# A change to a kernel

A Trainium2 kernel in raw Bass. Each change is traced through the code before it is run; then its result is given, and at the end why.

## The inputs

From the reference program:

~~~python
kernel_name = 'mk_cond_seq_d2_seqx_r2_d6ee20'
~~~

The reference program's inputs, by name, type and shape:

~~~text
x: float32 [4, 1024, 512]
cond_1024: float32 [4, 512]
mask_BxSxSx11_ik0: int32 [4, 1024, 1024, 11]
L0_cond_W_self: float32 [512, 1024]
L0_cond_b_self: float32 [512]
L0_cond_w_bias: float32 [11]
L0_cond_b_bias: float32 []
L0_cond_Wq: float32 [2, 512, 512]
L0_cond_bq: float32 [2, 512]
L0_cond_Wk: float32 [2, 512, 512]
L0_cond_bk: float32 [2, 512]
L0_cond_Wout: float32 [2, 16, 32, 512]
L0_cond_bout: float32 [2, 512]
L1_cond_W_mod: float32 [512, 3072]
L1_cond_b_mod: float32 [3072]
L1_cond_W_qkv: float32 [512, 3072]
L1_cond_W_out: float32 [1024, 512]
L1_cond_b_out: float32 [512]
L1_cond_W1: float32 [512, 2048]
L1_cond_b1: float32 [2048]
L1_cond_W2: float32 [2048, 512]
L1_cond_b2: float32 [512]
~~~

## The kernel

This version passes the check below. Parts that the changes do not touch are left out, as marked.

~~~python
import numpy as np
import concourse.bass as bass
from concourse import mybir
from collections import namedtuple
from contextlib import ExitStack
F32, F32R, I32 = mybir.dt.float32, mybir.dt.float32r, mybir.dt.int32
ACT = mybir.ActivationFunctionType
ALU = mybir.AluOpType
AX = mybir.AxisListType
P = 128
B, S, F = 4, 1024, 512
KC = F // P
BT = S // P
GT = 512 // P
# ... lines 15 to 23 left out
PAIRS = H1 // 2
MLP = 2048
EPS = 1e-5
def ring(ctx, nc, name, n, shape, dt):
    return [ctx.enter_context(nc.sbuf_tensor(f"{name}{i}", shape, dt)) for i in range(n)]
def over_raw(ctx, nc, name, shape, top=False):
    if top:
        raw = ctx.enter_context(nc.sbuf_tensor(name + "_raw", shape, F32, side="right"))
        return raw, nc.alloc_sbuf_tensor_at(name + "_rest", shape, F32R, offset=nc.sbuf_top)
    raw = ctx.enter_context(nc.sbuf_tensor(name + "_raw", shape, F32))
# ... lines 34 to 57 left out
def high(o, first, last=None):
    return o.high[:, first:last or first + 1]
def rest(o, first, last=None):
    return taken(o.rest_a, o.rest_b, first, last or first + 1)
def raw(o, first, last=None):
# ... lines 63 to 77 left out
def sems(ctx, nc, prefix, names):
    handles = [nc.alloc_semaphore(prefix + "_" + n) for n in names.split()]
    def clear():
        numbers = sorted(h.num for h in handles)
        for low in [n for n in numbers if n - 1 not in numbers]:
            high = low
            while high in numbers:
                high += 1
            nc.gpsimd.sem_clear(range(low, high))
        for h in handles:
            nc.release_semaphore(h)
    ctx.callback(clear)
    return handles
# ... lines 91 to 108 left out
def table_rows(queue, b, c4, bd, cg, pn, tab_in):
    for part in range(2):
        for r, row in enumerate((b, B)):
            dst = c4[2 * part + r:2 * part + r + 1, :].bitcast(F32)
# ... lines 113 to 123 left out
def graph_tables(nc, block, chain, first, place, t, ident, mod_t, gates, gp, cg, pn):
    GC = B * 4 * M0
    NT = 4
# ... lines 127 to 138 left out
    with ExitStack() as ctx:
# ... lines 140 to 433 left out
        def _(dve):
# ... lines 435 to 473 left out
            for d in range(2):
                dve.wait_ge(cg_done, d + 1)
                dst = cgs[:].rearrange("r (b h d m) -> r h d b m", b=B, h=H0 // NT, d=2)
# ... lines 477 to 481 left out
            for n in range(8 * KC):
# ... lines 483 to 486 left out
                dst = slice(4 * (j % 4), 4 * (j % 4) + 4)
# ... lines 488 to 539 left out
def graph_attention(nc, block, chain, first, tables_end, t, ident, mod_t, gp, cg, pn, y, w, x_first, norm, y1, w2):
# ... lines 541 to 553 left out
    with ExitStack() as ctx:
# ... lines 555 to 565 left out
        st, mv, ve, half, rstd = norm
# ... lines 567 to 583 left out
        wqk_in, w2_in, w_scaled, w_sums, w_high, w_rest = sems(chain, nc, "graph", "wqk_in w2_in w_scaled w_sums w_high w_rest")
        (rows_in, half_set, stats_done, aggr_done, var_ready, rstd_ready, z_done, zt_done, xm_done, xb_sums, xb_high, xb_rest, y1_in) = sems(
            chain, nc, "graph", "rows_in half_set stats_done aggr_done var_ready rstd_ready z_done zt_done xm_done xb_sums xb_high xb_rest y1_in")
        y_out = sems(chain, nc, "graph", " ".join("y_out%d" % i for i in range(2)))
# ... lines 588 to 606 left out
        def _(sp):
            def store(k):
                sp.wait_ge(y_done, k + 1)
                sp.dma_start(y[k * P:(k + 1) * P, :], yo[k % 2][:]).then_inc(y_out[k % 2], 16)
# ... lines 611 to 666 left out
        def _(act):
# ... lines 668 to 694 left out
            def modulate(n):
                act.wait_ge(zt_done, n + 1)
                for c in range(KC):
                    dst = raw(x_first, (0, 3, 1, 2)[c // 2 * 2 + n // 2])[:, 0, c % 2, n % 2 * P:(n % 2 + 1) * P]
# ... lines 699 to 820 left out
        def _(dve):
# ... lines 822 to 833 left out
            def x_rest(k):
# ... lines 835 to 927 left out
def norm_statistics(dve, rows, stats, mean_var, var_eps, sem, base, var_ready, loaded=()):
# ... lines 929 to 940 left out
def projections(nc, block, chain, t, ident, mod_t, y, q_t, k_t, v_n, xs, pair0, place, base_operands, norm, graph):
    NG = B * S // 512
    NQ = NG * PAIRS // 2
    NV = NG * 2
# ... lines 945 to 948 left out
    st, mv, ve, half, rstd = norm
    with ExitStack() as ctx:
# ... lines 951 to 954 left out
        x_first, w_first, w2_raw, y1 = base_operands
# ... lines 956 to 977 left out
        p_a, p_b, p_d, p_e = pm
        PRODUCTS = ((0, 0, p_a, True), (5, 5, p_b, True), (4, 3, p_d, True), (6, 4, p_e, True),
                    (1, 1, p_a, False), (2, 2, p_d, False), (3, 6, p_e, False))
        m_done, copies, sums, stats_done, var_ready, rstd_ready, w3_in, wv_in, xs_out, pair_in, pair_rounded = sems(
# ... lines 982 to 984 left out
        out_done = [sems(chain, nc, "proj", " ".join("out%d%d" % (u, n) for n in range(4))) for u in range(2)]
        z_done, t_done, xm_done = graph.z_done, graph.zt_done, graph.xm_done
        w_sums, w_high, w_rest = graph.w_sums, graph.w_high, graph.w_rest
        x_sums, x_high, x_rest = graph.xb_sums, graph.xb_high, graph.xb_rest
# ... lines 989 to 995 left out
        def _(sp):
# ... lines 997 to 1018 left out
            def store(v, quad):
                src = slots[v % 2][quad]
                ab, half_ = quad // 2, quad % 2
                if v < NQ:
                    g, p = divmod(v, PAIRS // 2)
                    b, col = g // 2, g % 2 * 512 + half_ * 256
                    dst = (q_t, k_t)[ab][b * PAIRS + 2 * p:b * PAIRS + 2 * p + 2, :, col:col + 256].rearrange("a p n -> p a n")
                    src = src[:].rearrange("p (a n) -> p a n", n=256)
                else:
                    g, s = V_TILES[(v - NQ) // 2], (v - NQ) % 2
                    b, row = g // 2, g % 2 * 512 + half_ * 256 + s * P
                    dst = v_n[b * PAIRS + 4 * ab:b * PAIRS + 4 * ab + 4, row:row + P, :].rearrange("a p d -> p a d")
                    src = src[:].rearrange("p (a d) -> p a d", d=P)
                sp.dma_start(dst, src).then_inc(out_done[v % 2][quad], 16)
# ... lines 1033 to 1068 left out
        def _(act):
            def modulate(g, n):
                r = g * GT + n
                act.wait_ge(t_done, r + 1)
                for c in range(KC):
                    dst = raw(x[g % 2], (0, 3, 1, 2)[c // 2 * 2 + n // 2])[:, 0, c % 2, n % 2 * P:(n % 2 + 1) * P]
# ... lines 1075 to 1077 left out
            def high_w(p, m):
                act.wait_ge(w_sums, 4 * p + 4)
                act.copy(flat(w[p].high[:, GROUPS[m][0]:GROUPS[m][1]]), flat(raw(w[p], *GROUPS[m]))).then_inc(w_high, 1)
            def high_x(g, m):
                act.wait_ge(x_sums, 4 * g + 4)
                act.copy(flat(x[g % 2].high[:, GROUPS[m][0]:GROUPS[m][1]]), flat(raw(x[g % 2], *GROUPS[m]))).then_inc(x_high, 1)
# ... lines 1084 to 1200 left out
        def _(dve):
            def stats(g, n):
                if n == 0:
                    dve.wait_ge(y_in[(g + 1) % 2], 16 * (1 + (g - 1) // 2))
                dve.bn_stats(st[:, n, :], yt[g % 2][:, n, :]).then_inc(stats_done, 1)
# ... lines 1206 to 1214 left out
            def normed(g, n):
                r = g * GT + n
                if n == 0:
                    dve.wait_ge(rstd_ready, g)
                if n >= 2:
                    dve.wait_ge(t_done, r - 1)
                dve.tensor_scalar(z[n % 2][:], yt[g % 2][:, n, :], mv[:, n, 0:1], rstd[:, n:n + 1],
                                  ALU.subtract, ALU.mult).then_inc(z_done, 1)
            def rest_w(p, m):
                dve.wait_ge(w_high, 4 * p + m + 1)
                dve.tensor_tensor(flat(rest(w[p], *GROUPS[m])), flat(raw(w[p], *GROUPS[m])), flat(high(w[p], *GROUPS[m])),
                                  ALU.subtract).then_inc(w_rest, 1)
            def rest_x(g, m):
                o = x[g % 2]
                dve.wait_ge(x_high, 4 * g + m + 1)
                dve.tensor_tensor(flat(rest(o, *GROUPS[m])), flat(raw(o, *GROUPS[m])), flat(high(o, *GROUPS[m])),
                                  ALU.subtract).then_inc(x_rest, 1)
# ... lines 1232 to 1235 left out
            def w_sum(p, n):
                block_sum(dve, w[p], SUMS_W, n, w_sums, 4 * p)
            def x_sum(g, n):
                if n == 0:
                    dve.wait_ge(xm_done, GT * (g + 1))
                block_sum(dve, x[g % 2], SUMS_X, n, x_sums, 4 * g)
# ... lines 1242 to 1254 left out
            def beside(v, step):
                g, p = divmod(v, PAIRS // 2)
                at_ = (p, step)
# ... lines 1258 to 1353 left out
def attention(nc, block, chain, t, ident, q_t, k_t, v_n, pair0, inv, o_t, wo, wo_raw, o_first, o_first_raw, last_ot, last_rb):
    STEPS = 2 * (S // P)
    QB = 4
    NP = B * PAIRS
# ... lines 1358 to 1363 left out
    def more(i, k):
        return k < TS or not (isinstance(i, int) and i == LAST)
    with ExitStack() as ctx:
# ... lines 1367 to 1395 left out
        def _(sp):
# ... lines 1397 to 1418 left out
            def store(p, u):
                spread(p, u)
                sp.wait_ge(o_scaled, p + 1)
                sp.dma_start(o_t[bass.ds(p, 1), :, :].rearrange("a d n -> d (a n)"), ot[u][:]).then_inc(o_stored, 16)
                sp.wait_ge(o_stored, 16 * p + 16)
                sp.sem_inc(o_free, 1)
# ... lines 1425 to 1493 left out
        def _(act):
# ... lines 1495 to 1500 left out
            def empty(i, k):
                dst, src = moved(0, i, k, act)
# ... lines 1503 to 1575 left out
        def _(dve):
# ... lines 1577 to 1593 left out
            def empty(i, k):
                dst, src = moved(1, i, k, dve)
                dve.tensor_copy(dst, src).then_inc(t_out[1], 1)
            def pair_step(i, k):
                for j in (k, k + 1):
                    if more(i, j + 2):
# ... lines 1600 to 1607 left out
            dve.sem_inc(t_out[1], 2)
            dve.memset(ri[:], 0.0).then_inc(ri_clear, 1)
            dve.wait_ge(ri_clear, 1)
            maximum(0, 0)
            maximum(1, 1)
            for k in range(0, TS, 2):
# ... lines 1614 to 1620 stand in the diff
    NG = 2 * B
    NP = B * PAIRS
    BLOCKS = 4 * NP
    STEPS = 16 * NP
    RB = 7
# ... lines 1626 to 1628 left out
    with ExitStack() as ctx:
# ... lines 1630 to 1638 left out
        bias = ring(ctx, nc, "c_bias", 2, [P, F], F32)
        z = over(nc, "c_z", x_first.place, 0, [P, GT, F], F32)
        y1 = over(nc, "d_y1", base, 86016, [P, GT, F], F32)
        st, mv, ve, half, rstd = norm
        po = banks(ctx, nc, "c_po", RB)
# ... lines 1644 to 1651 stand in the diff
        @block.sync
        def _(sp):
            def load_o(g):
                b, hf = g // 2, g % 2
                sp.dma_start(ot[:], o_t[b * PAIRS:(b + 1) * PAIRS, :, hf * 512:(hf + 1) * 512].rearrange("c p n -> p c n")
# ... lines 1657 to 1672 left out
            sp.wait_ge(att.o_scaled, NP)
            sp.dma_start(o_t[NP - 1], last_ot[:]).then_inc(att.o_stored, 16)
            for g in range(NG):
# ... lines 1676 to 1694 left out
                else:
# ... lines 1696 to 1702 left out
                    for n in range(GT):
                        if n == GT - 1:
                            sp.wait_ge(m_done, NG * GT)
                            sp.wait_ge(w1_in, 64)
                            load_w(sp, t, w[2], 2, w1_in, "w1")
                        sp.wait_ge(y_done, g * GT + n + 1)
                        sp.dma_start(y2[(g * GT + n) * P:(g * GT + n + 1) * P, :], yt[hf][:, n, :]).then_inc(y_out[hf], 16)
                    sp.wait_ge(w1_in, 96)
                    load_w(sp, t, w[3], 3, w1_in, "w1")
        @block.gpsimd
        def _(pool):
            pool.memset(half[:], -0.5).then_inc(half_set, 1)
            for g in range(NG):
# ... lines 1716 to 1721 left out
                for n in range(GT):
                    pool.tensor_tensor(yt[hf][:, n, :], yt[hf][:, n, :], bias[u][:], ALU.add).then_inc(y_bias, 1)
                if g == STATS_AT:
                    pool.wait_ge(half_set, 1)
                    pool.wait_ge(var_ready, 1)
                    pool.tensor_tensor(rstd[:], ve[:], half[:], ALU.pow).then_inc(rstd_ready, 1)
# ... lines 1728 to 1733 stand in the diff
            act.wait_ge(att.o_out, BLOCKS + 2)
            act.dma_start(b1[:], t["b1"].rearrange("(k p) -> p k", p=P), allow_slow_non_contiguous=True).then_inc(b_in, 16)
            def round_o(g):
                act.wait_ge(o_in, 16 * g)
                if g >= 2:
                    act.wait_ge(m_done, (g - 1) * GT)
                for c in range(KO):
                    act.copy(oh[g % 2][:, c, :], ot[:, c, :]).then_inc(rounded, 1)
            def modulate(n):
                act.wait_ge(zt_done, n + 1)
                for c in range(KC):
                    dst = raw(x_first, (0, 3, 1, 2)[c // 2 * 2 + n // 2])[:, 0, c % 2, n % 2 * P:(n % 2 + 1) * P]
                    i = act.activation(dst, pt[:, c * P:(c + 1) * P], ACT.Identity,
                                       bias=mod_t[:, 0, 3 * KC + c:3 * KC + c + 1], scale=mod_t[:, 0, 4 * KC + c:4 * KC + c + 1])
                i.then_inc(xm_done, 1)
            for g in range(NG):
                if g + 1 < NG:
                    round_o(g + 1)
                if g in (3, NG - 1):
                    p = g // 4
                    act.wait_ge(w_sums, 4 * p + 4)
# ... lines 1755 to 1791 left out
        def _(dve):
# ... lines 1793 to 1796 left out
            def rest_w(p, m):
                dve.wait_ge(w_high, 4 * p + m + 1)
                dve.tensor_tensor(flat(rest(w[p], *GROUPS[m])), flat(raw(w[p], *GROUPS[m])), flat(high(w[p], *GROUPS[m])),
                                  ALU.subtract).then_inc(w_rest, 1)
            def beside(r):
                if r in (11, 28):
                    p = r // 28
                    dve.wait_ge(w1_in, 32 * p + 32)
                    for n in range(4):
                        block_sum(dve, w[p], SUMS_W, n, w_sums, 4 * p)
                if r == 18:
                    dve.wait_ge(xm_done, GT)
                    for n in range(4):
                        block_sum(dve, x_first, SUMS_X, n, x_sums, 0)
                if r in (20, 21):
                    rest_w(0, 2 * (r - 20))
                    rest_w(0, 2 * (r - 20) + 1)
                if r in (25, 26):
                    for m in (2 * (r - 25), 2 * (r - 25) + 1):
# ... lines 1816 to 1821 stand in the diff
            for g in range(NG):
                hf, u = g % 2, g // 2 % 2
                if g + 1 < NG:
                    split(g + 1)
                if g == STATS_AT:
                    dve.wait_ge(y_done, GT)
                    norm_statistics(dve, yt[0], st, mv, ve, stats_done, 0, var_ready)
                if hf == 0:
                    dve.wait_ge(g_in[u], 32 * (g // 4) + 32)
                for n in range(GT):
                    r = g * GT + n
                    dve.wait_ge(m_done, r + 1)
                    if r >= 2:
                        dve.wait_ge(y_done, r - 1)
                    dve.tensor_tensor(gated[n % 2][:], po[r % RB][:], gate[u][:], ALU.mult).then_inc(gated_done, 1)
                    if r == Z_AT:
                        dve.wait_ge(rstd_ready, 1)
                        for k in range(GT):
# ... lines 1840 to 1846 stand in the diff
    NV = NG * NP
    NB = NV * 7
    ORDER = (0, 5, 4, 6, 1, 2, 3)
    RING, LEAD = 14, 7
    st, mv, ve, half, rstd = norm
    with ExitStack() as ctx:
# ... lines 1853 to 1857 left out
        y1 = prev.y1
        places = [at("blocks%d" % u, 57344 + 14336 * u, [P, 7, 512]) for u in range(2)]
        yt = [y1, at("y_second", 57344, [P, GT, F])]
        kept, total, second, third = [at(name, 65536 + 2048 * n, [P, 512]) for n, name in enumerate(("kept", "total", "second", "third"))]
        gated = [at("gated%d" % n, 73728 + 2048 * n, [P, 512]) for n in range(2)]
        gate = [at("gate%d" % n, 77824 + 2048 * n, [P, F]) for n in range(2)]
        bias = [at("bias%d" % n, 81920 + 2048 * n, [P, F]) for n in range(2)]
        pt = banks(ctx, nc, "d_pt", 2)
# ... lines 1866 to 1875 stand in the diff
        r_in = sems(chain, nc, "mlp", "r_in0 r_in1 r_in2 r_in3")
        y_in = sems(chain, nc, "mlp", "y_in0 y_in1")
        g_in = sems(chain, nc, "mlp", "g_in0 g_in1")
        y_out = sems(chain, nc, "mlp", "y_out0 y_out1")
        z_done, t_done, xm_done = prev.z_done, prev.zt_done, prev.xm_done
        w_sums, w_high, w_rest = prev.w_sums, prev.w_high, prev.w_rest
        x_sums, x_high, x_rest = prev.x_sums, prev.x_high, prev.x_rest
        w1_in, y1_in = prev.w1_in, prev.y1_in
        def free(engine, v, kind):
            if v >= 2:
                engine.wait_ge(out_done[v % 2][kind], 32 * (v // 2))
        def ring_place(n):
            return x[n % RING // 7], n % 7
        def block_of(n):
# ... lines 1890 to 1903 stand in the diff
                    sp.wait_ge(w2_in, 64 * p)
                rows = t["w2"].rearrange("(k p) f -> p k f", p=P)
                for i, (k, c) in enumerate(((0, 0), (1, 0), (1, 1), (0, 1))):
                    k0 = k * MLP // P // 2 + 2 * p
                    sp.dma_start(raw(w[p], i)[:, 0], rows[:, k0:k0 + 2, c * 256:(c + 1) * 256]).then_inc(w2_in, 16)
            def load_block(n):
                v, i = block_of(n)
                if n % 28 == 0:
                    for u in range(2):
                        for kind in range(2):
                            sp.wait_ge(out_done[u][kind], 32 * 2 * (n // 28 + 1))
                if n >= RING:
                    sp.wait_ge(n_done, n - RING + 1)
                if n >= 4:
                    sp.wait_ge(r_in[n % 4], 16 * (n // 4))
                o, r = ring_place(n)
                sp.dma_start(flat(raw(o, r)), gq[v][:, i, :]).then_inc(r_in[n % 4], 16)
# ... lines 1921 to 1924 left out
            def load_rows(g):
                sp.dma_start(yt[g % 2][:], y2[g * 512:(g + 1) * 512, :].rearrange("(a p) f -> p a f", p=P)).then_inc(y_in[g % 2], 16)
            def store_rows(g):
                sp.wait_ge(y_done, 4 * g + 4)
                sp.dma_start(out[g * 512:(g + 1) * 512, :].rearrange("(a p) f -> p a f", p=P), yt[g % 2][:]).then_inc(y_out[g % 2], 16)
            for n in range(2):
                sp.wait_ge(prev.y_out[n], 16 * (B - n) + 16 * GT * n)
            for v in range(NV):
                g, p = divmod(v, NP)
                if p == 2 and g + 2 < NG:
                    sp.wait_ge(z_done, GT * (g + 2))
# ... lines 1936 to 1950 stand in the diff
                    for u in range(2):
                        for kind in range(2):
                            sp.wait_ge(out_done[u][kind], 32 * NV // 2)
                    load_gate(0)
                    load_rows(1)
                    load_gate(1)
                g, k = divmod(n, 28)
                if k == 27 and g >= 1:
                    store_rows(g - 1)
                    if g + 1 < NG:
                        sp.wait_ge(y_out[(g - 1) % 2], 16 * ((g - 1) // 2 + 1))
                        load_rows(g + 1)
                        if g % 2 == 0 and g // 2 + 1 < B:
                            load_gate(g // 2 + 1)
            g = NG - 1
            for hf in range(2):
                sp.wait_ge(y_done, 4 * g + 3 + hf)
                for n in (2 * hf, 2 * hf + 1):
                    sp.dma_start(out[(g * GT + n) * P:(g * GT + n + 1) * P, :], yt[g % 2][:, n, :]).then_inc(y_out[g % 2], 16)
            sp.wait_ge(y_out[0], 16 * B)
            sp.wait_ge(y_out[1], 16 * (B - 1) + 64)
        @block.gpsimd
        def _(pool):
            def rstds(g):
                pool.wait_ge(var_ready, g)
# ... lines 1976 to 1982 stand in the diff
                    if n == 0:
                        pool.wait_ge(gelu_done, 4 * v + 3)
                    else:
                        pool.wait_ge(s_sums, 4 * v + n)
                    if n == 2:
                        pool.wait_ge(gelu_done, 4 * v + 4)
                    pool.tensor_tensor(u[:, o, :], u[:, a, :], u[:, b, :], op).then_inc(s_sums, 1)
            for g in range(NG):
# ... lines 1991 to 1996 left out
                for n in range(GT):
                    pool.tensor_tensor(yt[g % 2][:, n, :], yt[g % 2][:, n, :], bias[u][:], ALU.add).then_inc(y_bias, 1)
                pool.wait_ge(y_bias, GT * g + GT)
                for m, (hf, c) in enumerate(((1, 1), (0, 0), (0, 1), (1, 0))):
                    part = yt[g % 2][:, 2 * hf:2 * hf + 2, c * 256:(c + 1) * 256]
                    pool.wait_ge(gated_done, 4 * g + m + 1)
                    pool.tensor_tensor(part, part, gated[m % 2][:].rearrange("p (a f) -> p a f", f=256), ALU.add).then_inc(y_done, 1)
        @block.scalar
        def _(act):
            def modulate(g, n):
                r = g * GT + n
                act.wait_ge(t_done, r + 1)
                for c in range(KC):
                    dst = raw(x[g % 2], (0, 3, 1, 2)[c // 2 * 2 + n // 2])[:, 0, c % 2, n % 2 * P:(n % 2 + 1) * P]
# ... lines 2011 to 2013 left out
            def high_w(p, m):
                act.wait_ge(w_sums, 4 * p + 4)
                o = w[p % NP]
                act.copy(flat(high(o, *GROUPS[m])), flat(raw(o, *GROUPS[m]))).then_inc(w_high, 1)
            def high_x(g, m):
                act.wait_ge(x_sums, 4 * g + 4)
                act.copy(flat(high(x[g % 2], *GROUPS[m])), flat(raw(x[g % 2], *GROUPS[m]))).then_inc(x_high, 1)
# ... lines 2021 to 2024 left out
            def gelu(v, place, src):
                j = 2 * (v % NP) + (MLP // P // 2 if place in (1, 3) else 0)
                for i in range(2):
                    cols = slice(i * 256, (i + 1) * 256)
                    a = act.activation(places[v % 2][:, place, cols], src[:, cols], ACT.Gelu, bias=b1[:, j + i:j + i + 1])
                a.then_inc(gelu_done, 1)
            act.wait_ge(prev.b_in, 16)
            for v in range(NV):
                g, p = divmod(v, NP)
                u = places[v % 2]
                more = g + 1 < NG
# ... lines 2036 to 2041 stand in the diff
                if v == NV - 1:
                    for n in range(LEAD):
                        high_r(n)
                act.wait_ge(m_done, 7 * v + 5)
                free(act, v, 0)
                gelu(v, 0, p_a)
                act.wait_ge(sums, 5 * v + 3)
                gelu(v, 3, u[:, 3, :])
                if v == 0:
                    act.wait_ge(prev.y_done, B * BT)
                    for m in range(4):
                        high_w(2, m)
                if v == 1:
                    for n in range(2):
                        act.wait_ge(prev.y_out[n], 16 * (B - n) + 16 * GT * n)
                    for m in range(4):
                        high_w(3, m)
                if more and p == 1:
# ... lines 2060 to 2078 stand in the diff
                if k == 21:
                    act.wait_ge(n_done, 28 * g + 22)
                    if g:
                        act.wait_ge(d_sums, 7 * g)
                    else:
                        for u in range(2):
                            for kind in range(2):
                                act.wait_ge(out_done[u][kind], 32 * NV // 2)
                    act.copy(kept[:], acc[0][:]).then_inc(d_copies, 1)
        @block.tensor
        def _(pe):
            def transposes(g, n):
                r = g * GT + n
                pe.wait_ge(z_done, r + 1)
                if n >= 2:
                    pe.wait_ge(xm_done, r - 1)
# ... lines 2095 to 2097 left out
            def hidden(g, p, wi, xi, out_, start):
# ... lines 2099 to 2105 left out
                mm.then_inc(m_done, 1)
            def back(n, i, p):
                o, r = ring_place(n)
                wi = PRODUCTS[i][1]
                for s in range(2):
# ... lines 2111 to 2113 left out
                    for m, (a, b_) in enumerate(terms):
                        mm = pe.matmul(acc[i][:, s * 256:(s + 1) * 256], a, b_, start=(p == 0 and s == 0 and m == 0),
                                       stop=(p == NP - 1 and m == 5), skip_group_check=True)
                mm.then_inc(n_done, 1)
            def bank_free(v, step):
                if step == 0 and v:
                    pe.wait_ge(gelu_done, 4 * v - 3)
# ... lines 2121 to 2133 stand in the diff
            pe.wait_ge(xm_done, GT)
            for v in range(NV):
                g, p = divmod(v, NP)
                if p == 0:
                    pe.wait_ge(x_rest, 4 * g + 4)
                if g == 0:
# ... lines 2140 to 2148 stand in the diff
            for n in range(NB):
                v, i = divmod(n, 7)
# ... lines 2151 to 2156 stand in the diff
                    if i == 0:
                        pe.wait_ge(d_copies, g)
                    pe.wait_ge(d_sums, 7 * (g - 1) + (0, 1, 2, 4, 5, 6, 7)[i])
                pe.wait_ge(r_rest, n + 1)
                back(n, i, p)
        @block.vector
        def _(dve):
            def stats(g, n):
                if n == 0:
                    dve.wait_ge(y1_in, 16 * g)
                dve.bn_stats(st[:, n, :], y1[:, n, :]).then_inc(stats_done, 1)
            def variance(g):
                dve.wait_ge(stats_done, 5 * (g - 1) + 4)
                for n in range(GT):
                    i = dve.bn_aggr(mv[:, n, :], st[:, n, :])
                i.then_inc(stats_done, 1)
                dve.wait_ge(stats_done, 5 * (g - 1) + 5)
                if g > 1:
                    dve.wait_ge(rstd_ready, g - 1)
                dve.tensor_scalar(ve[:], mv[:, :, 1], EPS, None, ALU.add).then_inc(var_ready, 1)
            def normed(g, n):
                r = g * GT + n
                if n == 0:
                    dve.wait_ge(rstd_ready, g)
                if n >= 2:
                    dve.wait_ge(t_done, r - 1)
                dve.tensor_scalar(z[g % 2][n % 2][:], y1[:, n, :], mv[:, n, 0:1], rstd[:, n:n + 1],
                                  ALU.subtract, ALU.mult).then_inc(z_done, 1)
            def rest_w(p, m):
                o = w[p % NP]
                dve.wait_ge(w_high, 4 * p + m + 1)
                dve.tensor_tensor(flat(rest(o, *GROUPS[m])), flat(raw(o, *GROUPS[m])), flat(high(o, *GROUPS[m])),
                                  ALU.subtract).then_inc(w_rest, 1)
            def rest_x(g, m):
                o = x[g % 2]
                dve.wait_ge(x_high, 4 * g + m + 1)
                dve.tensor_tensor(flat(rest(o, *GROUPS[m])), flat(raw(o, *GROUPS[m])), flat(high(o, *GROUPS[m])),
                                  ALU.subtract).then_inc(x_rest, 1)
# ... lines 2195 to 2198 left out
            def w_sum(p, n):
                block_sum(dve, w[p % NP], SUMS_W if p < NP else SUMS_X, n, w_sums, 4 * p)
            def w2_sums(p):
                dve.wait_ge(w2_in, 64 * (p + 1))
                for n in range(4):
                    w_sum(NP + p, n)
            def x_sum(g, n):
                if n == 0:
                    dve.wait_ge(xm_done, GT * (g + 1))
                block_sum(dve, x[g % 2], SUMS_X, n, x_sums, 4 * g)
            def beside(v, step):
# ... lines 2210 to 2261 stand in the diff
            for v in range(NV):
                u = places[v % 2]
                dve.wait_ge(m_done, 7 * v + 2)
                dve.wait_ge(copies, v + 1)
                free(dve, v, 1)
                dve.tensor_tensor(u[:, 5, :], p_b[:], u[:, 4, :], ALU.add).then_inc(sums, 1)
                beside(v, 0)
                dve.wait_ge(m_done, 7 * v + 3)
                dve.wait_ge(sums, 5 * v + 1)
                dve.tensor_tensor(u[:, 6, :], p_d[:], u[:, 5, :], ALU.add).then_inc(sums, 1)
                beside(v, 1)
                dve.wait_ge(m_done, 7 * v + 4)
                dve.wait_ge(sums, 5 * v + 2)
                free(dve, v, 0)
# ... lines 2276 to 2282 stand in the diff
                beside(v, 4)
            def drained(g, i):
                if i == 0:
                    return
                dve.wait_ge(n_done, 28 * g + 21 + i + 1)
                s = 7 * g
                if i == 1:
                    if g == 0:
                        for u in range(2):
                            for kind in range(2):
                                dve.wait_ge(out_done[u][kind], 32 * NV // 2)
# ... lines 2294 to 2296 left out
                    dve.tensor_tensor(total[:], acc[1][:], kept[:], ALU.add).then_inc(d_sums, 1)
                if i == 2:
                    dve.wait_ge(d_sums, s + 1)
                    dve.tensor_tensor(second[:], acc[2][:], total[:], ALU.add).then_inc(d_sums, 1)
                if i == 3:
                    dve.wait_ge(d_sums, s + 2)
                    dve.tensor_tensor(third[:], acc[3][:], total[:], ALU.add).then_inc(d_sums, 1)
# ... lines 2304 to 2306 left out
                if m >= 2 or g:
                    dve.wait_ge(y_done, 4 * g + m - 1)
# ... lines 2309 to 2314 left out
                dve.tensor_tensor(gated[m % 2][:], acc[i][:], other[:], ALU.add).then_inc(d_sums, 1)
                dve.wait_ge(d_sums, s + 4 + m)
                b = g // 2 % 2
                c = (1, 0, 1, 0)[m]
                part = gated[m % 2][:].rearrange("p (a f) -> p a f", f=256)
                dve.tensor_tensor(part, part, gate[b][:, c * 256:(c + 1) * 256].unsqueeze(1).to_broadcast([P, 2, 256]),
                                  ALU.mult).then_inc(gated_done, 1)
# ... lines 2322 to 2333 stand in the diff
def program(nc, t, out):
    def scratch(name, shape, dt=F32):
        return nc.dram_tensor(name, shape, dt, kind="Internal").ap()
    gates = scratch("gates", (B, 2 * F))
    gp = scratch("graph_gp", (2, B, P, KC, A0))
# ... lines 2339 to 2348 left out
    gq = scratch("hidden_blocks", (2 * B * MLP // P // 4, P, 7, 512))
    with ExitStack() as ctx:
        ident = ctx.enter_context(nc.sbuf_tensor("ident", [P, P], F32))
        mod_t = ctx.enter_context(nc.sbuf_tensor("mod_t", [P, B, 6 * KC], F32))
        chain = ExitStack()
# ... lines 2354 to 2356 left out
        first = first_tile(nc, chain, place)
# ... lines 2358 to 2362 left out
        with chain, nc.Block(no_gpsimd_drain=True) as block:
            tables_end = graph_tables(nc, block, chain, first, place, t, ident, mod_t, gates, gp, cg, pn)
            with ExitStack() as part:
                w_first = [operands(part, nc, "w_qk%d" % p, 256) for p in range(2)]
                part.enter_context(nc.sbuf_tensor("x_first", [P, 11, KC // 2, 256], F32))
# ... lines 2368 to 2373 left out
                y1 = over(nc, "y1", place, 0, [P, GT, F], F32)
# ... lines 2375 to 2395 left out
        with ExitStack() as chain, nc.Block(no_gpsimd_drain=True) as block:
# ... lines 2397 to 2456 left out
~~~

## The check

Each version is built for the chip and then run in the instruction-level simulator with its race detector on. The run must end, and the outputs must be finite and agree with the reference within bounds. A version can fail by a data race, a semaphore race, a deadlock, NaN or inf, wrong values, a read of memory that it has not written, or a refusal by the build. The simulator fills memory that was never written with NaN and refuses most reads of bytes that still belong to an earlier tile.

## Change 1, to the kernel above

~~~diff
--- before.py
+++ after.py
@@ -1614,7 +1614,7 @@
                 pair_step(0, k)
             output(LAST, TS // QB - 1)
     return AttentionEnd(o_out, t_out, next_split, o_scaled, o_stored)
-OutputEnd = namedtuple("OutputEnd", "gated_done y_done y_out b_in z_done zt_done xm_done w_sums w_high w_rest x_sums x_high x_rest w1_in y1 y1_in")
+OutputEnd = namedtuple("OutputEnd", "gated_done y_done y_out b_in z_done zt_done xm_done w_sums w_high w_rest x_sums x_high x_rest w1_in y1 y1_in stats_done var_ready rstd_ready")
 def output_projection(nc, block, chain, t, ident, mod_t, gates, o_t, y, y2, wo, o_first, last_ot, w2_place, base, w, x_first,
                       norm, b1, att):
     KO = INNER // P
@@ -1644,8 +1644,8 @@
         pt, = banks(ctx, nc, "c_pt", 1)
         (rounded, o_split, o_in, m_done, gated_done, bias_done, y_bias, y_done, w1_in, y1_in, b_in, w_sums, w_high, w_rest) = sems(
             chain, nc, "outproj", "rounded o_split o_in m_done gated_done bias_done y_bias y_done w1_in y1_in b_in w_sums w_high w_rest")
-        half_set, stats_done, var_ready, rstd_ready, z_done, zt_done, xm_done, x_sums, x_high, x_rest = sems(
-            chain, nc, "outproj", "half_set stats_done var_ready rstd_ready z_done zt_done xm_done x_sums x_high x_rest")
+        half_set, stats_done, var_ready, rstd_ready, z_done, zt_done, xm_done, x_sums, x_high, x_rest, next_stats, next_var, next_rstd = sems(
+            chain, nc, "outproj", "half_set stats_done var_ready rstd_ready z_done zt_done xm_done x_sums x_high x_rest next_stats next_var next_rstd")
         y_in = sems(chain, nc, "outproj", "y_in0 y_in1")
         g_in = sems(chain, nc, "outproj", "g_in0 g_in1")
         y_out = sems(chain, nc, "outproj", "y_out0 y_out1")
@@ -1728,6 +1728,9 @@
                 for n in range(GT):
                     pool.wait_ge(y_bias, g * GT + n + 1)
                     pool.wait_ge(gated_done, g * GT + n + 1)
+                    if g == NG - 1 and n == GT - 1:
+                        pool.wait_ge(next_var, 1)
+                        pool.tensor_tensor(rstd[:], ve[:], half[:], ALU.pow).then_inc(next_rstd, 1)
                     pool.tensor_tensor(yt[hf][:, n, :], yt[hf][:, n, :], gated[n % 2][:], ALU.add).then_inc(y_done, 1)
         @block.scalar
         def _(act):
@@ -1816,6 +1819,16 @@
                         dve.wait_ge(x_high, m + 1)
                         dve.tensor_tensor(flat(rest(x_first, *GROUPS[m])), flat(raw(x_first, *GROUPS[m])), flat(high(x_first, *GROUPS[m])),
                                           ALU.subtract).then_inc(x_rest, 1)
+                if r == 29:
+                    dve.wait_ge(y1_in, 16)
+                    for n in range(GT):
+                        dve.bn_stats(st[:, n, :], y1[:, n, :]).then_inc(next_stats, 1)
+                    dve.wait_ge(next_stats, GT)
+                    for n in range(GT):
+                        i = dve.bn_aggr(mv[:, n, :], st[:, n, :])
+                    i.then_inc(next_stats, 1)
+                    dve.wait_ge(next_stats, GT + 1)
+                    dve.tensor_scalar(ve[:], mv[:, :, 1], EPS, None, ALU.add).then_inc(next_var, 1)
                 if r in (30, 31):
                     rest_w(1, 2 * (r - 30))
                     rest_w(1, 2 * (r - 30) + 1)
@@ -1840,7 +1853,8 @@
                             dve.tensor_scalar(z[:, k, :], yt[0][:, k, :], mv[:, k, 0:1], rstd[:, k:k + 1],
                                               ALU.subtract, ALU.mult).then_inc(z_done, 1)
                     beside(r)
-    return OutputEnd(gated_done, y_done, y_out, b_in, z_done, zt_done, xm_done, w_sums, w_high, w_rest, x_sums, x_high, x_rest, w1_in, y1, y1_in)
+    return OutputEnd(gated_done, y_done, y_out, b_in, z_done, zt_done, xm_done, w_sums, w_high, w_rest, x_sums, x_high, x_rest, w1_in, y1, y1_in,
+                     next_stats, next_var, next_rstd)
 def mlp(nc, block, chain, t, ident, mod_t, gates, y2, out, gq, base, x_first, w, norm, b1, prev):
     NG = B * S // 512
     NP = MLP // P // 4
@@ -1866,10 +1880,11 @@
         spare = banks(ctx, nc, "d_spare", 2)
         p_b, p_a, p_d, p_e = pm = banks(ctx, nc, "d_pm", 4)
         acc = pt + spare + pm
+        p_f = spare[0]
         PRODUCTS = ((0, 0, p_a, True), (5, 5, p_b, True), (4, 3, p_d, True), (6, 4, p_e, True),
-                    (1, 1, p_a, False), (2, 2, p_d, False), (3, 6, p_e, False))
-        m_done, copies, sums, gelu_done, s_sums, stats_done, var_ready, rstd_ready, w2_in = sems(
-            chain, nc, "mlp", "m_done copies sums gelu_done s_sums stats_done var_ready rstd_ready w2_in")
+                    (1, 1, p_a, False), (2, 2, p_f, True), (3, 6, p_e, False))
+        m_done, copies, sums, gelu_done, s_sums, w2_in = sems(chain, nc, "mlp", "m_done copies sums gelu_done s_sums w2_in")
+        stats_done, var_ready, rstd_ready = prev.stats_done, prev.var_ready, prev.rstd_ready
         n_done, r_high, r_rest, d_copies, d_sums, gated_done, bias_done, y_bias, y_done = sems(
             chain, nc, "mlp", "n_done r_high r_rest d_copies d_sums gated_done bias_done y_bias y_done")
         out_done = [sems(chain, nc, "mlp", "blocks%d_kept blocks%d_sums" % (u, u)) for u in range(2)]
@@ -1890,14 +1905,14 @@
             return n // 7, ORDER[n % 7]
         @block.sync
         def _(sp):
-            def store(v):
-                src, dst = places[v % 2], gq[v]
+            def store_kept(v):
                 sp.wait_ge(gelu_done, 4 * v + 4)
                 for first, last in ((0, 2), (3, 4)):
-                    sp.dma_start(dst[:, first:last, :], src[:, first:last, :]).then_inc(out_done[v % 2][0], 16)
+                    sp.dma_start(gq[v][:, first:last, :], places[v % 2][:, first:last, :]).then_inc(out_done[v % 2][0], 16)
+            def store_sums(v):
                 sp.wait_ge(s_sums, 4 * v + 4)
                 for first, last in ((2, 3), (4, 7)):
-                    sp.dma_start(dst[:, first:last, :], src[:, first:last, :]).then_inc(out_done[v % 2][1], 16)
+                    sp.dma_start(gq[v][:, first:last, :], places[v % 2][:, first:last, :]).then_inc(out_done[v % 2][1], 16)
             def load_w2(p):
                 sp.wait_ge(m_done, 7 * (NV - NP + p + 1))
                 if p:
@@ -1936,15 +1951,22 @@
                     sp.dma_start(y1[:], y2[(g + 2) * 512:(g + 3) * 512, :].rearrange("(a p) f -> p a f", p=P)).then_inc(y1_in, 16)
                 if g == NG - 1:
                     load_w2(p)
-                    if p == 0:
-                        sp.wait_ge(z_done, GT * NG)
-                        load_rows(0)
-                        for n in range(LEAD):
-                            load_block(n)
-                    if p == NP - 1:
-                        for n in range(LEAD, RING):
-                            load_block(n)
-                store(v)
+                store_kept(v)
+                store_sums(v)
+                if v == NV - NP:
+                    sp.wait_ge(z_done, GT * NG)
+                    load_rows(0)
+                    for n in range(4):
+                        load_block(n)
+                if v == NV - NP + 1:
+                    for n in range(4, LEAD):
+                        load_block(n)
+                if v == NV - 2:
+                    sp.wait_ge(m_done, 7 * NV)
+                    for n in range(LEAD, LEAD + 4):
+                        load_block(n)
+            for n in range(LEAD + 4, RING):
+                load_block(n)
             for n in range(RING, NB):
                 load_block(n)
                 if n == RING + 6:
@@ -1976,7 +1998,7 @@
                 pool.tensor_tensor(rstd[:], ve[:], half[:], ALU.pow).then_inc(rstd_ready, 1)
             for v in range(NV):
                 g, p = divmod(v, NP)
-                if p == 0 and g + 1 < NG:
+                if p == 0 and 1 <= g < NG - 1:
                     rstds(g + 1)
                 u = places[v % 2]
                 for n, (o, a, b, op) in enumerate(SUMS_W):
@@ -2036,6 +2058,15 @@
                 act.wait_ge(m_done, 7 * v + 1)
                 free(act, v, 1)
                 act.copy(u[:, 4, :], p_a[:]).then_inc(copies, 1)
+                if v:
+                    act.wait_ge(sums, 5 * v)
+                    gelu(v - 1, 1, places[(v - 1) % 2][:, 1, :])
+                if more and p == 3:
+                    high_x(g + 1, 2)
+                    high_x(g + 1, 3)
+                if v == NV - 2:
+                    for m in range(4):
+                        high_w(NP, m)
                 if more and p == 1:
                     modulate(g + 1, 0)
                     modulate(g + 1, 1)
@@ -2060,19 +2091,18 @@
                     modulate(g + 1, 2)
                     modulate(g + 1, 3)
                 if more and p == 2:
-                    for m in range(4):
-                        high_x(g + 1, m)
-                if not more and p in (1, 2):
-                    for m in range(4):
-                        high_w(NP + p - 1, m)
+                    high_x(g + 1, 0)
+                    high_x(g + 1, 1)
                 act.wait_ge(sums, 5 * v + 4)
                 gelu(v, 2, u[:, 2, :])
-                act.wait_ge(sums, 5 * v + 5)
-                gelu(v, 1, u[:, 1, :])
+            act.wait_ge(sums, 5 * NV)
+            gelu(NV - 1, 1, places[(NV - 1) % 2][:, 1, :])
+            for m in range(4):
+                high_w(NP + 1, m)
             for n in range(LEAD, NB + LEAD):
                 if n < NB:
                     high_r(n)
-                if n in (LEAD + 3, LEAD + 11):
+                if n in (LEAD + 5, LEAD + 13):
                     for m in range(4):
                         high_w(NP + 2 + (n - LEAD) // 8, m)
                 g, k = divmod(n - LEAD + 1, 28)
@@ -2121,13 +2151,13 @@
                 if step == 1 and v:
                     pe.wait_ge(sums, 5 * v - 4)
                 if step == 2 and v:
-                    pe.wait_ge(sums, 5 * v - 1)
+                    pe.wait_ge(sums, 5 * v - 3)
                 if step == 3 and v:
                     pe.wait_ge(sums, 5 * v)
                 if step == 4:
                     pe.wait_ge(copies, v + 1)
-                if step == 5:
-                    pe.wait_ge(sums, 5 * v + 2)
+                if step == 5 and v:
+                    pe.wait_ge(sums, 5 * v - 1)
                 if step == 6:
                     pe.wait_ge(sums, 5 * v + 3)
             pe.wait_ge(prev.gated_done, B * BT - 4)
@@ -2140,9 +2170,9 @@
                     pe.wait_ge(w_rest, 4 * p + 4)
                 for step, (wi, xi, out_, start) in enumerate(PRODUCTS):
                     bank_free(v, step)
+                    if v == 0 and step == 5:
+                        pe.wait_ge(prev.gated_done, B * BT)
                     hidden(g, p, wi, xi, out_, start)
-                    if v == 1 and step == 0:
-                        pe.wait_ge(prev.gated_done, B * BT)
                     if g + 1 < NG and p == 1 and step in (1, 5):
                         transposes(g + 1, step // 5 * 2)
                         transposes(g + 1, step // 5 * 2 + 1)
@@ -2151,6 +2181,8 @@
                 g, p = divmod(v, NP)
                 if g == 0:
                     pe.wait_ge(w_rest, 4 * (NP + p) + 4)
+                if n == 2:
+                    pe.wait_ge(sums, 5 * NV - 1)
                 if n == 4:
                     pe.wait_ge(gelu_done, 4 * NV)
                 if g and p == 0:
@@ -2210,52 +2242,56 @@
                 g, p = divmod(v, NP)
                 at_ = (p, step)
                 if g == 0:
-                    if at_ in ((0, 1), (0, 2)):
-                        if step == 1:
+                    if at_ == (0, 0):
+                        normed(1, 0)
+                        normed(1, 1)
+                    if at_ in ((0, 2), (0, 3)):
+                        if step == 2:
                             dve.wait_ge(w1_in, 96)
-                        w_sum(2, 2 * step - 2)
-                        w_sum(2, 2 * step - 1)
-                    if at_ in ((0, 3), (0, 4)):
-                        rest_w(2, 2 * step - 6)
-                        rest_w(2, 2 * step - 5)
-                    if at_ in ((1, 0), (1, 1)):
-                        if step == 0:
+                        w_sum(2, 2 * step - 4)
+                        w_sum(2, 2 * step - 3)
+                    if at_ in ((1, 0), (1, 2)):
+                        rest_w(2, step)
+                        rest_w(2, step + 1)
+                    if at_ in ((1, 3), (1, 4)):
+                        if step == 3:
                             dve.wait_ge(w1_in, 128)
-                        w_sum(3, 2 * step)
-                        w_sum(3, 2 * step + 1)
-                    if at_ in ((1, 3), (1, 4)):
-                        rest_w(3, 2 * step - 6)
-                        rest_w(3, 2 * step - 5)
-                if g + 1 < NG:
-                    if at_ in ((0, 0), (0, 1)):
-                        stats(g + 1, 2 * step)
-                        stats(g + 1, 2 * step + 1)
+                        w_sum(3, 2 * step - 6)
+                        w_sum(3, 2 * step - 5)
+                    if at_ in ((2, 0), (2, 4)):
+                        rest_w(3, step // 2)
+                        rest_w(3, step // 2 + 1)
+                elif g + 1 < NG:
                     if at_ == (0, 2):
+                        for n in range(GT):
+                            stats(g + 1, n)
+                    if at_ == (0, 3):
                         variance(g + 1)
                     if at_ == (0, 4):
                         normed(g + 1, 0)
                         normed(g + 1, 1)
+                if g + 1 < NG:
                     if at_ == (1, 2):
                         normed(g + 1, 2)
                         normed(g + 1, 3)
-                    if at_ in ((2, 1), (2, 2)):
-                        x_sum(g + 1, 2 * step - 2)
-                        x_sum(g + 1, 2 * step - 1)
-                    if p == 3 and step < 3:
-                        rest_x(g + 1, step)
-                        if step == 2:
-                            rest_x(g + 1, 3)
+                    if at_ in ((2, 2), (2, 3)):
+                        x_sum(g + 1, 2 * step - 4)
+                        x_sum(g + 1, 2 * step - 3)
+                    if at_ == (2, 4):
+                        rest_x(g + 1, 0)
+                    if at_ == (3, 0):
+                        rest_x(g + 1, 1)
+                    if at_ == (3, 2):
+                        rest_x(g + 1, 2)
+                        rest_x(g + 1, 3)
                 else:
                     if at_ == (1, 2):
                         w2_sums(0)
-                    if at_ in ((2, 0), (2, 1)):
-                        rest_w(NP, 2 * step)
-                        rest_w(NP, 2 * step + 1)
-                    if at_ == (2, 2):
+                    if at_ in ((2, 2), (2, 3)):
+                        rest_w(NP, 2 * step - 4)
+                        rest_w(NP, 2 * step - 3)
+                    if at_ == (2, 4):
                         w2_sums(1)
-                    if at_ in ((3, 0), (3, 1)):
-                        rest_w(NP + 1, 2 * step)
-                        rest_w(NP + 1, 2 * step + 1)
                     if p == 3 and step >= 2:
                         for n in (range(3), range(3, 5), range(5, LEAD))[step - 2]:
                             rest_r(n)
@@ -2276,7 +2312,7 @@
                 dve.tensor_tensor(u[:, 3, :], p_e[:], u[:, 6, :], ALU.add).then_inc(sums, 1)
                 beside(v, 2)
                 dve.wait_ge(m_done, 7 * v + 6)
-                dve.tensor_tensor(u[:, 2, :], p_d[:], u[:, 5, :], ALU.add).then_inc(sums, 1)
+                dve.tensor_tensor(u[:, 2, :], p_f[:], u[:, 6, :], ALU.add).then_inc(sums, 1)
                 beside(v, 3)
                 dve.wait_ge(m_done, 7 * v + 7)
                 dve.tensor_tensor(u[:, 1, :], p_e[:], u[:, 5, :], ALU.add).then_inc(sums, 1)
@@ -2322,12 +2358,15 @@
             for n in range(LEAD, NB + LEAD):
                 if n < NB:
                     rest_r(n)
-                if n in (LEAD + 1, LEAD + 9):
+                if n in (LEAD, LEAD + 1):
+                    for m in range(2):
+                        rest_w(NP + 1, 2 * (n - LEAD) + m)
+                if n in (LEAD + 3, LEAD + 11):
                     w2_sums(2 + (n - LEAD) // 8)
-                if n in (LEAD + 4, LEAD + 5, LEAD + 12, LEAD + 13):
+                if n in (LEAD + 6, LEAD + 7, LEAD + 14, LEAD + 15):
                     k = (n - LEAD) // 8
                     for m in range(2):
-                        rest_w(NP + 2 + k, 2 * ((n - LEAD) % 8 - 4) + m)
+                        rest_w(NP + 2 + k, 2 * ((n - LEAD) % 8 - 6) + m)
                 g, k = divmod(n - LEAD + 1, 28)
                 if k >= 21:
                     drained(g, k - 21)
~~~

### Trace

1. The hunks in order.
 - OutputEnd gains `next_stats`, `next_var`, `next_rstd`, allocated on `chain`.
 - outproj Pool computes `rstd` at the last g, n=3. outproj Vector at r==29 writes `st`, `mv`, `ve` from `y1`.
 - mlp: bank `p_f = spare[0]`; product (2,2) moves from `p_d` accumulate to `p_f` with start True. The statistics semaphores come from prev.
 - Sync: store is split and block loads move. Pool: `rstds` runs only for 1<=g<NG-1.
 - Scalar: place-1 gelu is deferred one v; the high_x and high_w positions move.
 - Tensor: `bank_free`, the prev.gated_done wait and the n==2 wait change.
 - Vector: `beside` is reordered, the place-2 sum reads `p_f` and `u[:,6]`, and tail rest_w moves.

2. Sum values. Sum 1: u5 = p_b+u4. Sum 2: u6 = p_d+u5. Sum 3: u3 = p_e+u6. Sum 4 was p_d(M4+M2)+u5 and is now p_f(M2)+u6 = M2+M4+u5, the same total. Sum 5: u1 = p_e(accumulated)+u5, unchanged. Is u6 complete for sum 4? Vector waits `sums, 5v+2` before sum 3. Values agree.

3. Bank frees in `bank_free`.
 - Step 2 (p_d) waits sums 5v-3 = 5(v-1)+2, after sum 2, the only p_d reader. Closed.
 - Step 5 (p_f) waits 5v-1 = 5(v-1)+4. Closed.
 - Step 6 waits 5v+3, after the p_e read. Step 3 waits 5v. Step 0 waits gelu_done 4v-3.

4. The gelu order changed. Before, it was 0,3,2,1 per v; now it is 0,3,2 in v and 1 at v+1. Step 0 of v needs the p_a reader gelu(v-1,0), count 4(v-1)+1 = 4v-3. gelu(v-1,1) precedes gelu(v,0), so 4v-3 is still gelu(v-1,0). Pool waits 4v+3 (after place 2) and 4v+4 (after place 1, issued at v+1). Counts agree.

5. Does the deferral make a cycle? gelu(v-1,1) comes after `act.wait_ge(m_done, 7*v+1)`, `free(act, v, 1)` and the copy into places[v%2] slot 4. free waits out_done[v%2][1] >= 32(v//2), the stores of v-2. Those need s_sums of v-2 and gelu_done 4(v-2)+4 = 4v-4, produced at iteration v-1. No cycle. Matmul step 0 of v needs 4v-3, from iteration v-1. Step 3 needs sums 5v, which Vector supplies without gelu. Closed.

6. In place, gelu(v-1,1) overwrites u1 after sum 5; sums 5v covers it. Vector writes u1 of v+1 in the same buffer after `free(dve, v, 0)`, which covers kept blocks 0,1,3. Sum 4 writes slot 2 (kind 1) behind free(dve,v,1). Does slot 2 then take an in-place gelu and go out as a kind-1 store (2,3)? Yes, after s_sums.

7. Pool statistics at the last block. Vector at r==29 writes `ve`; earlier readers are the Pool power at STATS_AT and the `normed` reads of `mv`, `rstd` at Z_AT. Z_AT is unseen, but the x_sum at r 18 waits xm_done GT, so z was issued before r=18. Vector's overwrite of `mv` follows its own earlier reads through that `xm_done` wait. The Pool overwrite of `rstd` follows next_var, issued after those reads, with 11 or more intervening instructions. The Trainium skill says a Vector semaphore fires on completion.

8. Does outproj deadlock? Pool waits next_var before the add for r=31. Vector at r=29 waits y1_in 16, and r=31 gating needs y_done 30, which is Pool's n=2 add. Sync loads y1 for y1_in in lines left out; `y1` is at base+86016. mlp's former `stats(1, ...)` waited `y1_in, 16`, satisfied by prev's load. Could that load sit behind y_done 32? The hidden load may need y2 rows already stored. Group 1 rows exist by r=8, and the printed tail has y2 stores but no y1 load after them. Its position is in lines left out.

9. mlp's use of the moved counts. `normed(1,0)` waits rstd_ready >= 1: next_rstd = 1. `variance(2)` waits stats_done 5(1)+4 = 9; next_stats after outproj is 5, plus 4 bn_stats = 9. Then 10 = 5(1)+5, and rstd_ready 1. var_ready becomes 2; Pool `rstds(2)` at g=1 waits var_ready 2. g=6 gives rstds(7), and g=7 none. rstds(1) is the outproj one. Counts close. Outproj's `stats_done` and `next_stats` are distinct, so norm_statistics is undisturbed.

10. y1 reload: the Sync load for g+2 follows z_done GT(g+2). With g=0, p=2 it waits z_done 8: prev's four plus normed(1,0..3). Statistics of group 1 precede. `stats(2,..)` waits y1_in 32. normed(1,0) now sits at (0,0); n>=2 waits t_done r-1, unchanged. mv, ve overwritten by variance(2) at v=4 come after normed(1,3) at v=1.

11. z in mlp. `normed(1,0)` at beside(0,0) writes z[1][0] with no wait on anything of outproj. The z places are left out. Previously it was (0,4) of v=0, so the write moves earlier by about four sums. At beside(0,0) Vector has passed m_done 2 and copies 1. Tensor reached m_done 1 only after prev.gated_done B*BT-4 = 28, and x_first, w use. Could z overlay `gated`, `gate`, `yt` or `bias` of outproj, still in use by Pool's last adds or Sync's last y2 stores? places[0] begins at 57344, and the same Vector already writes it in v=0 at slot 5 before beside(0,0), also with no prev wait. The z address itself is unseen.

12. Bank p_f. spare[0]'s outproj occupants are among the po ring of seven plus one pt. Sharing is guarded by prev.gated_done 32 before v=0 step 5. pt and spare take banks 0 to 3 by allocation order, so pm takes banks 4 to 7; with c_po before c_pt, po0..3 are banks 0..3. Transposes for group 1 come at v=1, after the wait. This closes.

13. `acc = pt + spare + pm`: acc[2] = spare[0] = p_f, acc[3] = spare[1], acc[4] = p_b, acc[5] = p_a, acc[6] = p_d. Back order is 0,5,4,6,1,2,3 by ORDER; n maps to i in `back(n, i, p)`, which indexes `acc[i]` with i = n%7. So n=2 uses acc[2] = p_f, last read by sum 4 of v=31: wait sums 5NV-1. n=4 waits gelu 4NV, covering p_b, p_a, p_d, and p_e is not in the first seven. acc[0], acc[1] are pt. Closed.

14. Sync tail cycles. At v=28 (NV-NP): load_w2(0) waits m_done 7*29. store_kept(28) waits gelu_done 4*28+4 = 116, given at Scalar v=29 after m_done 7*29+1; Tensor advances without Sync. Then load_block(0..3): n=0 waits out_done 64 for each kind, blocks 0..3 from v=0..; fine. load_w2(1) at v=29 waits m_done 210 and w2_in 64. Scalar at v=30 runs high_w(NP,m), waiting w_sums 4*4+4 = 20, which w2_sums(0) at (1,2) of v=29 supplies after w2_in 64. At v=29 step 2 Vector waits w2_in 64, which needs load_w2(0) only, issued before store 28. Closed.

15. w2_sums(1) at beside(30,4) waits w2_in 128, from load_w2(1), which Sync issues at v=29 after finishing v=28: store_sums(28), loads 0..3 with z_done GT*NG=32, reached at v=25. It needs gelu 116 at Scalar v=29, satisfied. Loads 0..3 overwrite ring x[0], used by g even; g=7 uses x[1]. Last use of x[0] was g=6, and load_w2(0)'s m_done 203 is past 196. load_block(4..6) is the same x[0]. LEAD..13 use x[1], needing m_done 224: the `m_done, 7*NV` wait is before n=7..10, after store(30). store_kept(30) needs gelu 124, at Scalar v=31. The new wait then needs all matmuls; Tensor needs Scalar and Vector only.

16. Does Vector in v=31 need loads not issued? rest_r(0..6) at steps 2..4 needs high_r(0..6), which Scalar does at v=31 after r_in; loads 0..6 were issued by v=29. load_w2(2) is issued at v=30: it waits m_done 217 and w2_in 128, and overwrites w[2], whose last hidden use is v=30. load_w2(3) at v=31 waits m_done 224. The tail w2_sums(2) at n=10 waits w2_in 192. Fine.

17. Tail: load_block(11..13) comes after store(31), which waits gelu 128 and s_sums; Scalar's gelu(31,1) follows sums 160 without those loads. high_w(5) waits w_sums 24, from beside(30,4). rest_w(5) at tail n=7,8 waits w_high 4*5+1..4 = 21..24; high_w(5) is issued before the tail loop. High_w(6) at Scalar n=12 needs w_sums 28; Vector supplies it at n=10, whose waits need rest_r(10) and high_r(10), earlier on Scalar. rest_w(6) at n=13,14 needs w_high 25..28, given at Scalar n=12. Tensor back for p=1 (n=7) needs w_rest 24, p=2 needs 28. drained begins at k>=21. No cycle: high_r(11..13) needs load 11+, not the back path. high_r(14) needs load 14 after n_done 1.

18. w_rest order across w[1]: load_w2(1) overwrites w[1] after m_done 210, past its last hidden use. Vector rest_w(3) at (2,0),(2,4): step 0 waits w_high 13,14; Scalar high_w(3) at the end of v=1 waits w_sums 16, issued at (1,3),(1,4). Scalar high_w(3) precedes gelu(1,2), needing sums only. Is there a cycle with Vector at (1,3)? It waits w1_in 128 only. Scalar high_w(2) at v=0 waits w_sums 12, from (0,2),(0,3). Tensor v=2 needs w_rest 12: (1,0),(1,2). Vector (1,2) waits w_high 12, given in v=0. Tensor v=3 needs 16, from (2,4), which waits m_done 7*2+5 only. That closes.

19. rest_x: (2,4) waits x_high 4g+5, high_x(·,0) at Scalar v p=2 before sums 5v+4; x_sums are done at (2,3). (2,3) follows sum 4 at Vector, so Scalar's x_sums wait is met. (3,2) needs high 2,3, issued at p=3 early. High_x(2) after gelu(v-1,1): free. Closed.

20. The riskiest access is `y1` read at r==29 with Pool's matching wait, held by `y1_in, 16` and next_var. Moved normed(1,0) rests on unseen z places. The printed counts all agree, so the forecast is a pass with some doubt over those hidden placements.

Verdict before the run: it passes the check (chance of passing: 72 in 100).

### Result

The version passed the check. It also gave the right result on a Trainium2 chip.

## Why change 1 passed

A near version failed with a data race:

~~~text
PsumBankConflict: PSUM bank conflict (core 0): PE WRITE(d_spare0) and the earlier DVE READ(c_po2) both use PSUM bank 2, partitions 0-31, and nothing orders them: the earlier instruction is DVE instruction #2446 and engine PE is only synchronized with DVE instructions through #2435.
Prior Instruction I-35133 : DVE TensorTensor wait:S[outproj_y_done]>=29 out=[dt.float32@c_gated0_set:[[512, 128], [1, 512]]] in=[dt.float32@c_po2_set:[[512, 128], [1, 512]], dt.float32@c_gate1_set:[[512, 128], [1, 512]]] op=AluOpType.mult  update:S[outproj_gated_done]++1
[cut]
~~~

From that version to this one:

~~~diff
--- before.py
+++ after.py
@@ -2171,7 +2171,7 @@
                 for step, (wi, xi, out_, start) in enumerate(PRODUCTS):
                     bank_free(v, step)
+                    if v == 0 and step == 5:
+                        pe.wait_ge(prev.gated_done, B * BT)
                     hidden(g, p, wi, xi, out_, start)
-                    if v == 1 and step == 0:
-                        pe.wait_ge(prev.gated_done, B * BT)
                     if g + 1 < NG and p == 1 and step in (1, 5):
                         transposes(g + 1, step // 5 * 2)
@@ -2182,4 +2182,6 @@
                 if g == 0:
                     pe.wait_ge(w_rest, 4 * (NP + p) + 4)
+                if n == 2:
+                    pe.wait_ge(sums, 5 * NV - 1)
                 if n == 4:
                     pe.wait_ge(gelu_done, 4 * NV)
~~~

The easiest break is the new first use of `p_f = spare[0]`. In block v=0, product (2,2) writes it with start True at step 5.

Allocation gives `pt` banks 0 and 1, `spare` 2 and 3, and `pm` 4 to 7. The output projection's `po` ring holds banks 0 to 6. Tile r=30 lies in `po[30 % 7] = po[2]`, bank 2, and is read by the Vector multiply that raises `gated_done` to 31. The opening wait `pe.wait_ge(prev.gated_done, B * BT - 4)` asks only for 28, so it covers r up to 27. That is enough for banks 4 to 6. At v=0 `bank_free` gives step 5 no wait, since its branch reads `if step == 5 and v`.

The passing version adds `if v == 0 and step == 5: pe.wait_ge(prev.gated_done, B * BT)`, a wait for 32, ahead of `hidden`.

The near version had that wait only at v == 1, step 0, behind that step's own `hidden`, so eight products of the phase came before it. Its message names this pair: the PE write of `d_spare0` and the DVE read of `c_po2` with wait `outproj_y_done>=29`, which is r=30, with PE synchronized only through #2435 and the read at #2446.

The deciding rule is the checker's, stated in the message. The Trainium skill's PSUM page agrees: two engines in one bank and quadrant must be kept apart, whatever the address.

The trace in hindsight. The forecast was right. Step 12 decided it: it placed po0..3 in banks 0 to 3 and found the wait for 32 before step 5. Step 20 nevertheless named the `y1` read as riskiest.

Step 6 has a slip in its wait: Vector writes u1 of v+1 in the same buffer after `free(dve, v + 1, 0)`, not `free(dve, v, 0)`. Step 8 is false: "y_done 30, which is Pool's n=2 add"; count 30 is the add of r=29, n=1. Step 18 is false: "which waits m_done 7*2+5 only"; `beside(2, 4)` follows m_done 7*2+7 = 21. Step 11 is false where it says that `normed(1,0)` writes `z[1][0]` "with no wait on anything of outproj": it runs `dve.wait_ge(rstd_ready, g)`, and `rstd_ready` is now the output projection's `next_rstd`, as step 9 says. None of these corrections opens a cycle.

Step 8 left the place of the `y1` load open and step 11 the `z` addresses, both on left-out lines. The pass settles both for the checker.

To carry over. When a product moves to a PSUM bank that its phase used only later before, find which tile of the previous phase last sat in that bank. Check that the first write, not only later rounds, waits for that tile's reader.
